# Regrouping the stores of the attention-plus-residual rows to DRAM ahead of the expert phase

A Trainium2 kernel in raw Bass, reviewed for correctness before it was run.

## The reference

~~~python
import numpy as np
import jax
import jax.numpy as jnp
def _softmax(x, axis=-1):
    return jax.nn.softmax(x, axis=axis)
def _gelu(x):
    return jax.nn.gelu(x, approximate=True)
def _silu(x):
    return jax.nn.silu(x)
def _sigmoid(x):
    return jax.nn.sigmoid(x)
def _layernorm(x, axis=-1, eps=1e-05):
    m = jnp.mean(x, axis=axis, keepdims=True)
    v = jnp.var(x, axis=axis, keepdims=True)
    return (x - m) / jnp.sqrt(v + eps)
def _scatter_add(tgt, idx, src, axis=0):
    return tgt.at[idx].add(src)
def _segment_sum(src, seg, n):
    return jax.ops.segment_sum(src, seg, n)
kernel_name = 'mk_prb_d1_jaxref_r4_950e2f'
def setup_inputs(seed: int=0):
    np.random.seed(seed)
    _w = jnp.asarray
    def _L0_attn_setup():
        import jax, jax.numpy as jnp
        import numpy as np
        B, S, E, H = (4, 512, 256, 16)
        HD = E // H
        key = jax.random.key(seed)
        ks = jax.random.split(key, 5)
        scale = 1.0 / np.sqrt(E)
        x = jax.random.normal(ks[0], (B, S, E), dtype=jnp.float32)
        Wqkv = jax.random.uniform(ks[1], (E, 3 * E), dtype=jnp.float32, minval=-scale, maxval=scale)
        bqkv = jax.random.uniform(ks[2], (3 * E,), dtype=jnp.float32, minval=-scale, maxval=scale)
        Wout = jax.random.uniform(ks[3], (E, E), dtype=jnp.float32, minval=-scale, maxval=scale)
        bout = jax.random.uniform(ks[4], (E,), dtype=jnp.float32, minval=-scale, maxval=scale)
        return {'x': x, 'Wqkv': Wqkv, 'bqkv': bqkv, 'Wout': Wout, 'bout': bout}
    _L0_attn_in = _L0_attn_setup()
    def _L0_ffn_setup():
        import jax, jax.numpy as jnp
        import numpy as np
        B, S, H, F, E = (4, 512, 256, 1024, 8)
        key = jax.random.key(seed)
        ks = jax.random.split(key, 8)
        s = 1.0 / np.sqrt(H)
        sf = 1.0 / np.sqrt(F)
        return {'x': jax.random.normal(ks[0], (B, S, H), jnp.float32), 'wr': jax.random.uniform(ks[1], (H, E), jnp.float32, -s, s), 'br': jax.random.uniform(ks[2], (E,), jnp.float32, -s, s), 'w1': jax.random.uniform(ks[3], (E, H, F), jnp.float32, -s, s), 'b1': jax.random.uniform(ks[4], (E, F), jnp.float32, -s, s), 'w2': jax.random.uniform(ks[5], (E, F, H), jnp.float32, -sf, sf), 'b2': jax.random.uniform(ks[6], (E, H), jnp.float32, -sf, sf)}
    _L0_ffn_in = _L0_ffn_setup()
    _d = {'L0_attn_x': _L0_attn_in['x'], 'L0_attn_Wqkv': _L0_attn_in['Wqkv'], 'L0_attn_bqkv': _L0_attn_in['bqkv'], 'L0_attn_Wout': _L0_attn_in['Wout'], 'L0_attn_bout': _L0_attn_in['bout'], 'L0_ffn_wr': _L0_ffn_in['wr'], 'L0_ffn_br': _L0_ffn_in['br'], 'L0_ffn_w1': _L0_ffn_in['w1'], 'L0_ffn_b1': _L0_ffn_in['b1'], 'L0_ffn_w2': _L0_ffn_in['w2'], 'L0_ffn_b2': _L0_ffn_in['b2']}
    _x0 = _d['L0_attn_x']
    _d['L0_attn_x'] = jax.random.normal(jax.random.fold_in(jax.random.key(seed), 1), (1, 4096, 256), dtype=_x0.dtype)
    del _x0
    return _d
def reference(L0_attn_x, L0_attn_Wqkv, L0_attn_bqkv, L0_attn_Wout, L0_attn_bout, L0_ffn_wr, L0_ffn_br, L0_ffn_w1, L0_ffn_b1, L0_ffn_w2, L0_ffn_b2):
    def _L0_attn_ref(x, Wqkv, bqkv, Wout, bout):
        import jax, jax.numpy as jnp
        import numpy as np
        B, S, E, H = (4, 512, 256, 16)
        HD = E // H
        b, s, e = x.shape
        qkv = x @ Wqkv + bqkv
        qkv = qkv.reshape(b, s, H, 3 * HD)
        q, k, v = (qkv[..., :HD], qkv[..., HD:2 * HD], qkv[..., 2 * HD:])
        scores = jnp.einsum('bqhd,bkhd->bhqk', q, k) / jnp.sqrt(jnp.float32(HD))
        attn = jax.nn.softmax(scores, axis=-1)
        out = jnp.einsum('bhqk,bkhd->bqhd', attn, v).reshape(b, s, e)
        return out @ Wout + bout
    def _L0_ffn_ref(x, wr, br, w1, b1, w2, b2):
        import jax, jax.numpy as jnp
        import numpy as np
        B, S, H, F, E = (4, 512, 256, 1024, 8)
        scores = jnp.einsum('bsh,he->bse', x, wr) + br
        expert_id = jnp.argmax(scores, axis=-1)
        h = jnp.einsum('bsh,ehf->ebsf', x, w1) + b1[:, None, None, :]
        h = jax.nn.gelu(h, approximate=False)
        y = jnp.einsum('ebsf,efh->ebsh', h, w2) + b2[:, None, None, :]
        one_hot = jax.nn.one_hot(expert_id, E, dtype=x.dtype)
        out = jnp.einsum('ebsh,bse->bsh', y, one_hot)
        return out
    x = L0_attn_x
    xn = _layernorm(x, axis=-1)
    x = x + _L0_attn_ref(xn, L0_attn_Wqkv, L0_attn_bqkv, L0_attn_Wout, L0_attn_bout) + _L0_ffn_ref(xn, L0_ffn_wr, L0_ffn_br, L0_ffn_w1, L0_ffn_b1, L0_ffn_w2, L0_ffn_b2)
    return x
_drawn_inputs = setup_inputs
def setup_inputs(seed=0):
    import zlib
    import numpy as np
    out = dict(_drawn_inputs(seed))
    spreads = {}
    factors = {'L0_attn_Wqkv': 6.394, 'L0_ffn_b1': 4.473, 'L0_ffn_b2': 3.143, 'L0_attn_bout': 3.301}
    for name, (base, spread) in spreads.items():
        noise = np.random.default_rng([zlib.crc32(name.encode()), seed]).standard_normal(out[name].shape)
        drawn = base * np.exp(spread * noise) if base else spread * noise
        out[name] = jnp.asarray(drawn.astype(out[name].dtype))
    for name, factor in factors.items():
        out[name] = (out[name] * factor).astype(out[name].dtype)
    return out
~~~

## The kernel before

This version passed the check below.

Parts that the change does not touch are left out, as marked.

~~~python
import concourse.bass as bass
from concourse import mybir
from contextlib import ExitStack
F32 = mybir.dt.float32
BF16 = mybir.dt.bfloat16
I32 = mybir.dt.int32
ACT = mybir.ActivationFunctionType
ALU = mybir.AluOpType
X_AXIS = mybir.AxisListType.X
P = 128
S = 4096
E = 256
H = 16
D = E // H
KH = E // P
TILES = S // P
EPS = 1e-5
PARTS = 3
SPLIT_ROWS = 6 * D
SHIFT_ROWS = SPLIT_ROWS + PARTS
QB = 512
NQB = S // QB
UNITS = H * NQB
QT = QB // P
KT = S // P
KCHUNK = 1024
NKC = S // KCHUNK
CHUNKS = QT * NKC
ITEMS = CHUNKS + 1
BATCH = 4
NBATCH = KT // BATCH
PV_LAG = 4
LATE = 1 + PV_LAG // BATCH
PBUFS = 16
STBUFS = 3
VCOL = 32
KBUFS = 3
DMA = 16
QUERY_GROUPS = ((0, 3, 0), (3, 2, 1), (5, 1, 2))
KEY_GROUPS = ((0, 3, 0), (3, 2, 0), (5, 1, 0))
N_EXPERTS = 8
F = 1024
FT = F // P
RB = 256
RT = RB // P
GBUFS = 4
BLOCKS = S // RB + N_EXPERTS - 1
SLOTS = BLOCKS * RB
COUNT_STEPS = S // RB
# ... lines 50 to 57 left out
def build(nc, x, w_qk, w_vr, b_qk, b_vr, w_out, b_out, w1, b1, w2, b2,
          c_ident, c_identb, c_before, c_ones, c_route, c_tokens, out):
    ctx = ExitStack()
    with ctx:
        def sb(name, shape, dtype=F32):
            return ctx.enter_context(nc.sbuf_tensor(name, shape, dtype))
        def sem(name):
            return ctx.enter_context(nc.semaphore(name))
        q_parts = nc.dram_tensor("q_parts", (H, PARTS, D, S), BF16).ap()
        k_parts = nc.dram_tensor("k_parts", (H, PARTS, D, S), BF16).ap()
        token_rows = nc.dram_tensor("token_rows", (S + 1, 2, E), F32).ap()
        slot_tokens = nc.dram_tensor("slot_tokens", (SLOTS, 1), I32).ap()
        x_sb = sb("x_sb", [P, TILES, E])
        wide = sb("wide", [P, TILES, E])
        big = sb("big", [P, KH * S])
# ... lines 73 to 118 left out
        rest = sb("rest", [P, 2, QT])
        max_parts = sb("max_parts", [P, PARTS * QT], BF16)
        max_rows = sb("max_rows", [PARTS * QT, 2, P], BF16)
        o_pairs = sb("o_pairs", [P, QT, 2, D + 1])
        o_sum = sb("o_sum", [P, QT, D + 1])
        inv_sum = sb("inv_sum", [P, QT])
        wqk_sb = sb("wqk_sb", [P, KH, 2 * E])
        wvr_sb = sb("wvr_sb", [P, KH, E + N_EXPERTS])
        wout_sb = sb("wout_sb", [P, KH, E])
        bqk_sb = sb("bqk_sb", [P, 4])
        bvr_sb = sb("bvr_sb", [P, E + N_EXPERTS])
        bout_sb = sb("bout_sb", [P, E])
        ident = sb("ident", [P, P])
        identb = sb("identb", [P, P], BF16)
        stats = sb("stats", [P, TILES, 6])
        mean_var = sb("mean_var", [P, TILES, 2])
        var_eps = sb("var_eps", [P, TILES])
        std = sb("std", [P, TILES])
        rstd = sb("rstd", [P, TILES])
        newton = sb("newton", [P, TILES])
        newton2 = sb("newton2", [P, TILES])
        w_flat = wide[:, :, :].rearrange("p t e -> p (t e)")
        qk_f32 = w_flat[:, 0:4 * 512].rearrange("p (m s) -> p m s", m=4)
        qk_rest = w_flat[:, 4 * 512:8 * 512].rearrange("p (m s) -> p m s", m=4)
        qk_stage = w_flat[:, 8 * 512:14 * 512].bitcast(BF16).rearrange("p (m a s) -> p m a s", m=4, a=PARTS)
        pv_sb = sb("pv_sb", [P, QB])
        o_cols = sb("o_cols", [P, QB])
        scores = sb("scores", [P, KT, N_EXPERTS])
        oT = sb("oT", [P, 2, KH, P])
        ring = ctx.enter_context(nc.psum_tensor("ring", [P, 2, 2, 512], F32))
        st = ctx.enter_context(nc.psum_tensor("st", [P, STBUFS, 512], F32))
        pv = ctx.enter_context(nc.psum_tensor("pv", [P, 512], F32))
        def bank(n):
            return ring[:, n // 2, n % 2, :]
        x_loaded = [sem(f"x_loaded{c}") for c in range(4)]
        w_loaded = sem("w_loaded")
        vec = sem("vec")
        var_ready = sem("var_ready")
        std_ready = sem("std_ready")
        xn_ready = sem("xn_ready")
        tr_ready = sem("tr_ready")
        tr_copied = sem("tr_copied")
        v_ready = sem("v_ready")
        v_copied = sem("v_copied")
        qk_ready = sem("qk_ready")
        qk_f32_ready = sem("qk_f32_ready")
        qk_copied = sem("qk_copied")
        rest_ready = sem("rest_ready")
        part2_ready = sem("part2_ready")
        part3_ready = sem("part3_ready")
        stored = [sem(f"stored{n}") for n in range(4)]
        sp_turns = sem("sp_turns")
        pool_turns = sem("pool_turns")
        k_first = sem("k_first")
        k_loaded = sem("k_loaded")
        qm_loaded = [sem(f"qm_loaded{n}") for n in range(2)]
        qe_loaded = [sem(f"qe_loaded{n}") for n in range(2)]
        ones_ready = sem("ones_ready")
        ring_full = sem("ring_full")
        ring_free = sem("ring_free")
        st_ready = sem("st_ready")
        exp_done = sem("exp_done")
        pv_done = sem("pv_done")
        pv_copied = sem("pv_copied")
        neg_ready = sem("neg_ready")
        pool_own = sem("pool_own")
        parts_ready = sem("parts_ready")
        inv_ready = sem("inv_ready")
        o_ready = sem("o_ready")
        aux_copied = sem("aux_copied")
        pairs_summed = sem("pairs_summed")
        out_scaled = sem("out_scaled")
        v_unit_ready = sem("v_unit_ready")
        bias_added = sem("bias_added")
        ot_ready = sem("ot_ready")
        ot_copied = sem("ot_copied")
        proj_ready = sem("proj_ready")
        proj_added = sem("proj_added")
        xn_stored = sem("xn_stored")
        one_hot_ready = sem("one_hot_ready")
        ranks_ready = sem("ranks_ready")
        ranks_copied = sem("ranks_copied")
        slots_ready = sem("slots_ready")
        zeroed = sem("zeroed")
        zeros_stored = sem("zeros_stored")
        now_ready = sem("now_ready")
        scattered = sem("scattered")
        slot_tok_loaded = sem("slot_tok_loaded")
        w_ready = [sem(f"w_ready{n}") for n in range(2)]
        gather_ready = sem("gather_ready")
        gathered = [sem(f"gathered{n}") for n in range(2)]
        xgT_ready = sem("xgT_ready")
        xgT_copied = sem("xgT_copied")
        h_ready = sem("h_ready")
        gelu_done = sem("gelu_done")
        y_ready = sem("y_ready")
        y_copied = sem("y_copied")
        y_stored = [sem(f"y_stored{n}") for n in range(2)]
        y_biased = sem("y_biased")
        sum_stored = sem("sum_stored")
        xv = x.rearrange("(t p) e -> p t e", p=P)
        CH = TILES // 4
        W_LOADS = 13
        W_BLOCK = 4 * DMA
        QK_LOADS = 3 * DMA
        QE_LOADS = 2 * QK_LOADS
        block = ctx.enter_context(nc.Block())
        @block.sync
        def _(sp):
            for c in range(4):
                sp.dma_start(x_sb[:, c * CH:(c + 1) * CH, :], xv[:, c * CH:(c + 1) * CH, :]).then_inc(x_loaded[c], 16)
            sp.dma_start(ident[:, :], c_ident).then_inc(w_loaded, 16)
            sp.dma_start(identb[:, :], c_identb).then_inc(w_loaded, 16)
            sp.dma_start(wvr_sb[:, :, :], w_vr.rearrange("(k p) n -> p k n", p=P)).then_inc(w_loaded, 16)
            sp.dma_start(bvr_sb[:, :], b_vr.partition_broadcast(P)).then_inc(w_loaded, 16)
            sp.dma_start(wqk_sb[:, :, :], w_qk.rearrange("(k p) n -> p k n", p=P)).then_inc(w_loaded, 16)
            sp.dma_start(bqk_sb[:, :], b_qk).then_inc(w_loaded, 16)
            sp.dma_start(wout_sb[:, :, :], w_out.rearrange("(k p) n -> p k n", p=P)).then_inc(w_loaded, 16)
            sp.dma_start(bout_sb[:, :], b_out.partition_broadcast(P)).then_inc(w_loaded, 16)
            sp.dma_start(before[:, :], c_before).then_inc(w_loaded, 16)
            sp.dma_start(ones[:, :], c_ones).then_inc(w_loaded, 16)
            sp.dma_start(route_c[:, :], c_route.partition_broadcast(P)).then_inc(w_loaded, 16)
            sp.dma_start(tokens[:, :], c_tokens).then_inc(w_loaded, 16)
            sp.dma_start(b1_all[:, :], b1).then_inc(w_loaded, 16)
            for c in range(4):
                sp.wait_ge(xn_ready, (c + 1) * CH)
                sp.dma_start(token_rows[0:S, 0, :].rearrange("(t p) e -> p t e", p=P)[:, c * CH:(c + 1) * CH, :],
                             xn[:, c * CH:(c + 1) * CH, :]).then_inc(xn_stored, 16)
            sp.wait_ge(zeroed, 2)
            for half in range(2):
                sp.dma_start(token_rows[S:S + 1, half, :], zero_row[:, :]).then_inc(zeros_stored, 16)
            sp.dma_start(slot_tokens.rearrange("(p c) o -> p (c o)", p=P), no_tokens[:, :]).then_inc(zeros_stored, 16)
            def store_parts(nc_, mt):
                dst = (q_parts, q_parts, k_parts, k_parts)[mt]
                h0 = 8 * (mt % 2)
                wait_alone(sp, part3_ready, 4 * nc_ + mt + 1, sp_turns)
                for part in range(PARTS):
                    sp.dma_start(dst[h0:h0 + 8, part, :, bass.ds(nc_ * 512, 512)],
                                 qk_stage[:, mt, part, :]).then_inc(stored[mt], 16)
            with sp.Fori(0, S // 512) as nc_:
                for mt in range(4):
                    store_parts(nc_, mt)
            for n in range(4):
                wait(sp, stored[n], S // 512 * PARTS * DMA)
            def load_keys(head, at, signal):
                for g, n, part in KEY_GROUPS:
                    sp.dma_start(keys[g * D:(g + n) * D, at:at + S],
                                 k_parts[head, part:part + n, :, :].rearrange("a d s -> (a d) s")).then_inc(signal, 16)
            def load_queries(unit, to, signal):
                src = q_parts[bass.ds((unit >> 3) & 15, 1), :, :, bass.ds((unit & 7) * QB, QB)]
                for g, n, part in QUERY_GROUPS:
                    one = src[:, part:part + 1, :, :].rearrange("h a d s -> (h a) d s")
                    sp.dma_start(to[g * D:(g + n) * D, :], one.to_broadcast([n, D, QB])).then_inc(signal, 16)
            load_keys(0, 0, k_first)
            load_queries(0, q_max[:, 0, :], qm_loaded[0])
            load_queries(1, q_max[:, 1, :], qm_loaded[1])
            load_keys(1, S, k_loaded)
            def step(i, t, keys_too=True, exp=True, ahead=True):
                s = 2 * i + t
                if keys_too:
                    wait_alone(sp, k_loaded, QK_LOADS + QK_LOADS * s, sp_turns)
                    wait_alone(sp, st_ready, KT * s, sp_turns)
                    eighth = (s & 7) * 512
                    slot = ((s >> 3) + 2) % KBUFS
                    for g, n, part in KEY_GROUPS:
                        sp.dma_start(keys[g * D:(g + n) * D, bass.ds(slot * S + eighth, 512)],
                                     k_parts[bass.ds(((s >> 3) + 2) & 15, 1), part:part + n, :, bass.ds(eighth, 512)]
                                     .rearrange("h a d s -> (h a d) s")).then_inc(k_loaded, 16)
                if exp:
                    wait_alone(sp, st_ready, KT * s, sp_turns)
                    load_queries(s + 1, q_exp[:, 1 - t, :], qe_loaded[1 - t])
                if ahead:
                    wait_alone(sp, ring_full, ring_base(s), sp_turns)
                    load_queries((s + 3) & 127, q_max[:, 1 - t, :], qm_loaded[1 - t])
                if exp:
                    wait(sp, aux_copied, s + 2)
                    for part in range(PARTS):
                        sp.dma_start(q_exp[SPLIT_ROWS + part:SPLIT_ROWS + part + 1, 1 - t, :]
                                     .rearrange("a (q c) -> a q c", q=QT),
                                     max_rows[part * QT:(part + 1) * QT, 1 - t, :]).then_inc(qe_loaded[1 - t], 16)
            wait(sp, ring_full, 16)
            load_queries(2, q_max[:, 0, :], qm_loaded[0])
            step(-1, 1, keys_too=False, ahead=False)
            step(0, 0)
            step(0, 1)
            with sp.Fori(1, TILES + 2) as i:
                step(i, 0)
                step(i, 1)
            sp.wait_ge(scattered, TILES * 16)
            sp.dma_start(slot_tok[:, :], slot_tokens.rearrange("(c p) o -> p (c o)", p=P),
                         allow_slow_non_contiguous=True).then_inc(slot_tok_loaded, 16)
            with sp.Fori(TILES + 2, 63) as i:
                step(i, 0)
                step(i, 1)
            step(63, 0, keys_too=False, ahead=False)
            wait(sp, k_loaded, QK_LOADS + QK_LOADS * 126)
            wait(sp, qm_loaded[0], QK_LOADS * 65)
            def load_expert(b, t):
                e = sp.value_load(block_expert[0:1, bass.ds(b, 1)], min_val=0, max_val=N_EXPERTS - 1)
                sp.dma_start(w1_sb[:, t, :, :], w1[bass.ds(e, 1), :, :, :].rearrange("x p k f -> (x p) k f")).then_inc(w_ready[t], 16)
                sp.dma_start(w2_sb[:, t, :, :], w2[bass.ds(e, 1), :, :, :].rearrange("x p f e -> (x p) f e")).then_inc(w_ready[t], 16)
                sp.dma_start(b1_sb[:, t, :], b1_all[:, bass.ds(e * FT, FT)]).then_inc(w_ready[t], 16)
                sp.dma_start(b2_sb[:, t, :], b2[bass.ds(e, 1), :].rearrange("x e -> (x e)").partition_broadcast(P)).then_inc(w_ready[t], 16)
            sp.wait_ge(v_unit_ready, UNITS)
            load_expert(0, 0)
            load_expert(1, 1)
            for c in range(4):
                wait(sp, proj_added, (c + 1) * CH)
                sp.dma_start(token_rows[0:S, 1, :].rearrange("(t p) e -> p t e", p=P)[:, c * CH:(c + 1) * CH, :],
                             x_sb[:, c * CH:(c + 1) * CH, :]).then_inc(sum_stored, 16)
            def expert_step(b, t):
                wait_alone(sp, y_copied, b + 1, sp_turns)
                load_expert(b + 2, t)
            with sp.Fori(0, (BLOCKS - 3) // 2) as i:
                expert_step(2 * i, 0)
                expert_step(2 * i + 1, 1)
            expert_step(BLOCKS - 3, 0)
        @block.tensor
        def _(pe):
            pe.wait_ge(w_loaded, W_LOADS * 16)
            def value_tile(kt):
                wait(pe, tr_copied, kt // 2 + 1)
                wait(pe, v_copied, kt - 2)
                for k in range(KH):
                    last = nc.tensor.matmul(st[:, kt % STBUFS, 0:E + N_EXPERTS], xnT[:, k, kt * P:(kt + 1) * P],
                                            wvr_sb[:, k, :], start=(k == 0), stop=(k == KH - 1))
                last.then_inc(v_ready, 1)
            for n in range(TILES // 2):
                pe.wait_ge(xn_ready, 2 * n + 2)
                wait(pe, tr_copied, n - 3)
                for k in range(KH):
                    for u in range(2):
                        last = nc.tensor.transpose(bank(n % 4)[:, (2 * k + u) * P:(2 * k + u + 1) * P],
                                                   xn[:, 2 * n + u, k * P:(k + 1) * P], ident[:, :])
                last.then_inc(tr_ready, 1)
            def qk_item(c, mt):
                wait(pe, qk_copied, 4 * c + mt - 3)
                for k in range(KH):
                    last = nc.tensor.matmul(bank(mt), wqk_sb[:, k, mt * P:(mt + 1) * P],
                                            xnT[:, k, bass.ds(c * 512, 512)], start=(k == 0), stop=(k == KH - 1))
                last.then_inc(qk_ready, 1)
            for mt in range(4):
                pe.wait_ge(tr_copied, TILES // 2 - 3 + mt)
                qk_item(0, mt)
            with pe.Fori(1, S // 512) as c:
                for mt in range(4):
                    qk_item(c, mt)
            for kt in range(TILES):
                value_tile(kt)
            pe.wait_ge(qk_copied, 32)
            pe.wait_ge(ones_ready, 3)
            def max_chunk(s, t, c, par, key0):
                if c == CHUNKS // 2 + 1:
                    wait(pe, aux_copied, s + 2)
                else:
                    wait(pe, ring_free, CHUNKS * (s + 2) + c - (1 if c != CHUNKS // 2 else 0))
                qt, kc = c // NKC, c % NKC
                for half in range(2):
                    last = nc.tensor.matmul(ring[:, par, half, :], q_max[0:SPLIT_ROWS, t, qt * P:(qt + 1) * P],
                                            keys[0:SPLIT_ROWS, bass.ds(key0 + kc * KCHUNK + half * 512, 512)],
                                            start=True, stop=True)
                last.then_inc(ring_full, 1)
            def aux(s, par, maxima, sums):
                wait(pe, ring_free, CHUNKS * (s + 2) + CHUNKS // 2 - 1 if not (isinstance(s, int) and s > 125) else CHUNKS * UNITS)
                wait(pe, aux_copied, s if isinstance(s, int) and s == UNITS else 0)
                if sums:
                    wait(pe, pv_copied, s)
                    for qt in range(QT):
                        last = nc.tensor.transpose(ring[:, par, 0, qt * P:(qt + 1) * P],
                                                   pv_sb[:, qt * P:(qt + 1) * P], ident[:, :])
                if maxima:
                    wait(pe, parts_ready, s + 2)
                    last = nc.tensor.transpose(ring[:, par, 1, :].bitcast(BF16)[0:PARTS * QT, 0:P],
                                               max_parts[:, :], identb[:, :])
                last.then_inc(ring_full, 1)
            def pv_batch(s, t, b):
                wait(pe, exp_done, KT * s + BATCH * (b + 1))
                if b == 0:
                    wait(pe, ranks_copied, 1)
                    wait(pe, pv_copied, s)
                    wait(pe, v_unit_ready, s + 1)
                for j in range(BATCH * b, BATCH * (b + 1)):
                    c = 32 * (j % 4)
                    last = nc.tensor.matmul(pv[c:c + VCOL, :], v_unit[:, t, j, :], probs[:, j % PBUFS, :],
                                            start=(j < 4), stop=(j >= KT - 4))
                last.then_inc(pv_done, 1)
            def step(i, t, maxima=True, exp=True, prev=True, aux_max=True, aux_sum=True, base=None):
                s = 2 * i + t
                base = ring_base(s) if base is None else base
                has_aux = aux_max or aux_sum
                if maxima:
                    wait(pe, qm_loaded[t], QK_LOADS * (i + 2))
                    wait(pe, k_first, QK_LOADS)
                    wait(pe, k_loaded, QK_LOADS if isinstance(s, int) and s < 2 else QK_LOADS * s)
                    max_keys = (((s + 2) >> 3) % KBUFS) * S
                if exp:
                    exp_keys = ((s >> 3) % KBUFS) * S
                    wait(pe, qe_loaded[t], QE_LOADS * (i + 1))
                k = 0
                first = (base % 2) if isinstance(base, int) else (1 + t) % 2
                for j in range(KT):
                    if exp:
                        if j == 0:
                            wait(pe, exp_done, KT * s - 1)
                        elif j == 1:
                            wait(pe, exp_done, KT * s)
                        elif j > 2:
                            wait(pe, exp_done, KT * s + j - 2)
                        nc.tensor.matmul(st[:, j % STBUFS, :], keys[0:SHIFT_ROWS, bass.ds(exp_keys + j * P, P)],
                                         q_exp[0:SHIFT_ROWS, t, :], start=True, stop=True).then_inc(st_ready, 1)
                    if maxima and j % 2 == 1:
                        max_chunk(s, t, j // 2, (first + k) % 2, max_keys)
# ... lines 431 to 452 left out
            END = ring_base(126)
# ... lines 454 to 458 left out
            def project(n):
                wait(pe, ot_copied, n + 1)
                wait(pe, proj_added, n - 1)
                for k in range(KH):
                    last = nc.tensor.matmul(bank(2 + n % 2)[:, 0:E], oT[:, n % 2, k, :], wout_sb[:, k, :],
# ... lines 464 to 504 left out
            def expert_step(i, u, ahead=True):
# ... lines 506 to 509 left out
                output(b, t)
            pe.wait_ge(proj_added, TILES)
            turn_block(0, 0)
            for u in range(GBUFS):
# ... lines 514 to 520 left out
        def _(act):
            for c in range(4):
                act.wait_ge(var_ready, c + 1)
                nc.scalar.activation(std[:, c * CH:(c + 1) * CH], var_eps[:, c * CH:(c + 1) * CH], ACT.Sqrt).then_inc(std_ready, 1)
            for n in range(TILES // 2):
                act.wait_ge(tr_ready, n + 1)
# ... lines 527 to 571 left out
            END = ring_base(126)
# ... lines 573 to 604 left out
        def _(dve):
# ... lines 606 to 610 left out
            def normalise(c):
                lo, hi = c * CH, (c + 1) * CH
                dve.wait_ge(std_ready, c + 1)
                chained(nc.vector.reciprocal(rstd[:, lo:hi], std[:, lo:hi]))
                chained(nc.vector.tensor_tensor(newton[:, lo:hi], rstd[:, lo:hi], rstd[:, lo:hi], ALU.mult))
                chained(nc.vector.tensor_tensor(newton2[:, lo:hi], newton[:, lo:hi], var_eps[:, lo:hi], ALU.mult))
                chained(nc.vector.tensor_scalar(newton[:, lo:hi], newton2[:, lo:hi], -0.5, 1.5, ALU.mult, ALU.add))
                chained(nc.vector.tensor_tensor(std[:, lo:hi], rstd[:, lo:hi], newton[:, lo:hi], ALU.mult))
                for n in range(lo, hi):
                    nc.vector.tensor_scalar(xn[:, n, :], x_sb[:, n, :], mean_var[:, n, 0:1], std[:, n:n + 1],
                                            ALU.subtract, ALU.mult).then_inc(xn_ready, 1)
            for c in range(4):
                lo, hi = c * CH, (c + 1) * CH
                dve.wait_ge(x_loaded[c], 16)
                for n in range(lo, hi):
                    ins = nc.vector.bn_stats(stats[:, n, :], x_sb[:, n, :])
                    ins.then_inc(vec, 1)
                    count[0] += 1
                dve.wait_ge(vec, count[0])
                for n in range(lo, hi):
                    ins = nc.vector.bn_aggr(mean_var[:, n, :], stats[:, n, :])
                    ins.then_inc(vec, 1)
                    count[0] += 1
                dve.wait_ge(vec, count[0])
                nc.vector.tensor_scalar(var_eps[:, lo:hi], mean_var[:, lo:hi, 1], EPS, None, ALU.add).then_inc(var_ready, 1)
                if c:
                    normalise(c - 1)
# ... lines 638 to 739 left out
            for n in range(TILES):
                dve.wait_ge(proj_ready, n + 1)
                nc.vector.tensor_tensor(x_sb[:, n, :], bank(2 + n % 2)[:, 0:E], x_sb[:, n, :], ALU.add).then_inc(proj_added, 1)
            def turned(b, t):
                wait(dve, xgT_ready, b + 1)
# ... lines 745 to 760 left out
            turned(0, 0)
            expert_step(0, 0)
            expert_step(0, 1)
            with dve.Fori(1, BLOCKS // 2) as i:
                expert_step(i, 0)
                expert_step(i, 1)
            expert_step(BLOCKS // 2, 0, ahead=False)
        @block.gpsimd
        def _(pool):
            nc.gpsimd.memset(no_tokens[:, :], S).then_inc(zeroed, 1)
            pool.wait_ge(zeroed, 1)
            nc.gpsimd.memset(zero_row[:, :], 0.0).then_inc(zeroed, 1)
            pool.wait_ge(zeroed, 2)
            nc.gpsimd.memset(keys[SPLIT_ROWS:SHIFT_ROWS, :], 1.0).then_inc(ones_ready, 1)
            pool.wait_ge(ones_ready, 1)
            nc.gpsimd.memset(v_unit[:, :, :, D:D + 1], 1.0).then_inc(ones_ready, 1)
            pool.wait_ge(ones_ready, 2)
            nc.gpsimd.memset(v_unit[:, :, :, D + 1:VCOL], 0.0).then_inc(ones_ready, 1)
            def qk_item(c, mt):
                n = 4 * c + mt
                wait(pool, part2_ready, n + 1)
                nc.gpsimd.tensor_tensor(qk_stage[:, mt, 2, :], qk_rest[:, mt, :], qk_stage[:, mt, 1, :], ALU.subtract).then_inc(part3_ready, 1)
            with pool.Fori(0, S // 512) as c:
                for mt in range(4):
                    qk_item(c, mt)
            pool.wait_ge(xn_ready, TILES)
            pool.wait_ge(w_loaded, W_LOADS * 16)
            def values(u, to):
                wait_alone(pool, pv_done, NBATCH * (u - 1), pool_turns)
                nc.gpsimd.tensor_copy(v_unit[:, to, :, 0:D], v_all[:, bass.ds((u >> 3) & 15, 1), :, :].rearrange("p h k d -> p (h k) d")).then_inc(v_unit_ready, 1)
            def step(i, t, sums=True):
                u = 2 * i + t + 1
                wait_alone(pool, neg_ready, u + 1, pool_turns)
                nm = neg_max[:, 1 - t, :]
                p = [max_parts[:, n * QT:(n + 1) * QT] for n in range(PARTS)]
                nc.gpsimd.tensor_copy(p[0], nm).then_inc(pool_own, 1)
                wait(pool, pool_own, 3 * u + 1)
                nc.gpsimd.tensor_tensor(rest[:, 0, :], nm, p[0], ALU.subtract).then_inc(pool_own, 1)
                wait_alone(pool, pool_own, 3 * u + 2, pool_turns)
                nc.gpsimd.tensor_copy(p[1], rest[:, 0, :]).then_inc(pool_own, 1)
                wait(pool, pool_own, 3 * u + 3)
                nc.gpsimd.tensor_tensor(p[2], rest[:, 0, :], p[1], ALU.subtract).then_inc(parts_ready, 1)
                values(u, 1 - t)
                if sums:
                    scale(u - 1)
            def scale(s):
                o = o_cols[:, :].rearrange("p (q g v) -> p q g v", q=QT, g=P // VCOL)[:, :, :, 0:D + 1]
                wait(pool, aux_copied, s + 2)
                nc.gpsimd.tensor_tensor(o_pairs[:, :, :, :], o[:, :, 0:2, :], o[:, :, 2:4, :], ALU.add).then_inc(pairs_summed, 1)
                wait(pool, pairs_summed, s)
                nc.gpsimd.tensor_tensor(o_sum[:, :, :], o_pairs[:, :, 0, :], o_pairs[:, :, 1, :], ALU.add).then_inc(o_ready, 1)
                if isinstance(s, int) and s == 1:
                    pool.wait_ge(xn_stored, 4 * 16)
                wait_alone(pool, inv_ready, s, pool_turns)
                u = s - 1
                nc.gpsimd.tensor_tensor(attn_out[:, bass.ds((u & 7) * QT, QT), bass.ds(((u >> 3) & 15) * D, D)],
                                        o_sum[:, :, 0:D], inv_sum[:, :].unsqueeze(2).to_broadcast([P, QT, D]), ALU.mult).then_inc(out_scaled, 1)
            pool.wait_ge(v_copied, TILES)
            step(-1, 1, sums=False)
            step(0, 0, sums=False)
            step(0, 1)
            pool.wait_ge(slots_ready, 1)
            pool.wait_ge(zeros_stored, 3 * 16)
            with pool.Fori(1, TILES + 1) as i:
                step(i, 0)
                nc.gpsimd.tensor_copy(slot_now[:, :], slots[:, bass.ds(i - 1, 1)]).then_inc(now_ready, 1)
                nc.gpsimd.tensor_copy(token_now[:, :], tokens[:, bass.ds(i - 1, 1)]).then_inc(now_ready, 1)
                wait_alone(pool, now_ready, 2 * i, pool_turns)
                nc.gpsimd.indirect_dma_start(out=slot_tokens, out_offset=bass.IndirectOffsetOnAxis(ap=slot_now[:, :], axis=0),
                                             in_=token_now[:, :], in_offset=None).then_inc(scattered, 16)
                step(i, 1)
                wait_alone(pool, scattered, DMA * i, pool_turns)
                tile_n = x_sb[:, bass.ds(i - 1, 1), :].rearrange("p n e -> p (n e)")
                nc.gpsimd.tensor_tensor(tile_n, tile_n, bout_sb[:, :], ALU.add).then_inc(bias_added, 1)
            with pool.Fori(TILES + 1, 63) as i:
                step(i, 0)
                step(i, 1)
            step(63, 0)
            scale(127)
            scale(128)
            def gather(b, u, i):
                t = u % 2
                wait_alone(pool, xgT_ready, b - 1, pool_turns)
                wait_alone(pool, y_copied, b - GBUFS + 1, pool_turns)
                wait_alone(pool, y_stored[t], RT * DMA * (i - 1), pool_turns)
                nc.gpsimd.tensor_copy(block_tokens[:, u, :], slot_tok[:, bass.ds(b * RT, RT)]).then_inc(gather_ready, 1)
                wait_alone(pool, gather_ready, b + 1, pool_turns)
                for r in range(RT):
                    nc.gpsimd.indirect_dma_start(out=rows_g[:, u, r, :, :].rearrange("p a e -> p (a e)"), out_offset=None,
                                                 in_=token_rows.rearrange("s a e -> s (a e)"),
                                                 in_offset=bass.IndirectOffsetOnAxis(ap=block_tokens[:, u, r:r + 1], axis=0)).then_inc(gathered[t], 16)
            def scatter(b, u):
                t = u % 2
                wait_alone(pool, y_copied, b + 1, pool_turns)
                for r in range(RT):
                    nc.gpsimd.indirect_dma_start(out=out, out_offset=bass.IndirectOffsetOnAxis(ap=block_tokens[:, u, r:r + 1], axis=0),
                                                 in_=y_sb[:, t, r, :], in_offset=None, bounds_check=S - 1, oob_is_err=False).then_inc(y_stored[t], 16)
            def blocks_of(i, count):
                for u in range(count):
                    gather(GBUFS * i + u + 2, (u + 2) % GBUFS, i * (GBUFS // 2) + (u + 2) // 2)
                    scatter(GBUFS * i + u, u)
            pool.wait_ge(slot_tok_loaded, 16)
            pool.wait_ge(sum_stored, 4 * 16)
            gather(0, 0, 0)
            gather(1, 1, 0)
            blocks_of(0, GBUFS)
            with pool.Fori(1, (BLOCKS - 2) // GBUFS) as i:
                blocks_of(i, GBUFS)
            blocks_of((BLOCKS - 2) // GBUFS, (BLOCKS - 2) % GBUFS)
            scatter(BLOCKS - 2, (BLOCKS - 2) % GBUFS)
            scatter(BLOCKS - 1, (BLOCKS - 1) % GBUFS)
            pool.wait_ge(y_stored[0], RT * DMA * (BLOCKS // 2 + 1))
            pool.wait_ge(y_stored[1], RT * DMA * (BLOCKS // 2))
def kernel(**inputs):
    import numpy as np
    import concourse.bacc as bacc
    from concourse.bass_utils import run_bass_kernel_spmd
    a = {n: np.asarray(v) for n, v in inputs.items()}
    wqkv = a["L0_attn_Wqkv"].reshape(E, H, 3, D)
    bqkv = a["L0_attn_bqkv"].reshape(H, 3, D)
    import ml_dtypes
    arrays = {
        "x": a["L0_attn_x"].reshape(S, E),
        "w_qk": np.concatenate([wqkv[:, :, n, :].reshape(E, E) for n in (0, 1)], axis=1),
        "w_vr": np.concatenate([wqkv[:, :, 2, :].reshape(E, E), a["L0_ffn_wr"]], axis=1),
        "b_qk": np.ascontiguousarray(np.concatenate([bqkv[:, n, :].reshape(E) for n in (0, 1)]).reshape(4, P).T),
        "b_vr": np.concatenate([bqkv[:, 2, :].reshape(E), a["L0_ffn_br"]]),
        "w_out": a["L0_attn_Wout"],
        "b_out": a["L0_attn_bout"],
        "w1": a["L0_ffn_w1"].reshape(N_EXPERTS, KH, P, F).transpose(0, 2, 1, 3),
        "b1": a["L0_ffn_b1"].reshape(N_EXPERTS * FT, P).T,
        "w2": a["L0_ffn_w2"].reshape(N_EXPERTS, FT, P, E).transpose(0, 2, 1, 3),
        "b2": a["L0_ffn_b2"],
        "c_ident": np.eye(P, dtype=np.float32),
        "c_identb": np.eye(P, dtype=ml_dtypes.bfloat16),
        "c_before": np.triu(np.ones((P, P), np.float32), 1),
        "c_ones": np.ones((P, P), np.float32),
        "c_route": np.concatenate([np.tile(RB * np.arange(COUNT_STEPS), N_EXPERTS), N_EXPERTS - np.arange(N_EXPERTS),
                                   np.arange(BLOCKS)]).astype(np.float32),
        "c_tokens": np.arange(S, dtype=np.int32).reshape(TILES, P).T,
    }
    arrays = {n: np.ascontiguousarray(v) for n, v in arrays.items()}
    nc = bacc.Bacc("TRN2", target_bir_lowering=False, num_devices=1)
    args = [nc.dram_tensor(n, v.shape, mybir.dt.from_np(v.dtype), kind="ExternalInput").ap() for n, v in arrays.items()]
    out = nc.dram_tensor("out", (S, E), F32, kind="ExternalOutput").ap()
    build(nc, *args, out)
    r = run_bass_kernel_spmd(nc, [arrays], core_ids=[0])
    return r.results[0]["out"].reshape(1, S, E)
~~~

## The change

Before the expert phase, the sync engine copies the finished residual sums from `x_sb` into the second half of `token_rows`, from which Pool later gathers rows by token. The change lists the tile ranges in `SUM_STORES` and cuts the last quarter into six tiles and two. Most of that quarter can then leave while the last two projections are still being added, and the store that remains before the first gather is short. Pool's wait is derived from the length of the list.

~~~diff
--- before.py
+++ after.py
@@ -217,8 +217,9 @@
         y_biased = sem("y_biased")
         sum_stored = sem("sum_stored")
         xv = x.rearrange("(t p) e -> p t e", p=P)
         CH = TILES // 4
+        SUM_STORES = ((0, CH), (CH, 2 * CH), (2 * CH, 3 * CH), (3 * CH, TILES - 2), (TILES - 2, TILES))
         W_LOADS = 13
         W_BLOCK = 4 * DMA
         QK_LOADS = 3 * DMA
         QE_LOADS = 2 * QK_LOADS
@@ -321,12 +322,12 @@
                 sp.dma_start(b2_sb[:, t, :], b2[bass.ds(e, 1), :].rearrange("x e -> (x e)").partition_broadcast(P)).then_inc(w_ready[t], 16)
             sp.wait_ge(v_unit_ready, UNITS)
             load_expert(0, 0)
             load_expert(1, 1)
-            for c in range(4):
-                wait(sp, proj_added, (c + 1) * CH)
-                sp.dma_start(token_rows[0:S, 1, :].rearrange("(t p) e -> p t e", p=P)[:, c * CH:(c + 1) * CH, :],
-                             x_sb[:, c * CH:(c + 1) * CH, :]).then_inc(sum_stored, 16)
+            for lo, hi in SUM_STORES:
+                wait(sp, proj_added, hi)
+                sp.dma_start(token_rows[0:S, 1, :].rearrange("(t p) e -> p t e", p=P)[:, lo:hi, :],
+                             x_sb[:, lo:hi, :]).then_inc(sum_stored, 16)
             def expert_step(b, t):
                 wait_alone(sp, y_copied, b + 1, sp_turns)
                 load_expert(b + 2, t)
             with sp.Fori(0, (BLOCKS - 3) // 2) as i:
@@ -859,9 +860,9 @@
                 for u in range(count):
                     gather(GBUFS * i + u + 2, (u + 2) % GBUFS, i * (GBUFS // 2) + (u + 2) // 2)
                     scatter(GBUFS * i + u, u)
             pool.wait_ge(slot_tok_loaded, 16)
-            pool.wait_ge(sum_stored, 4 * 16)
+            pool.wait_ge(sum_stored, len(SUM_STORES) * 16)
             gather(0, 0, 0)
             gather(1, 1, 0)
             blocks_of(0, GBUFS)
             with pool.Fori(1, (BLOCKS - 2) // GBUFS) as i:
~~~

## The check

The check is the build for the chip, then a run in the instruction-level simulator with its race detector on. The run must end, and the outputs must be finite and agree with the reference within bounds. The ways it can end:

A. it passes
B. a data race: two accesses to the same memory (SBUF, PSUM or DRAM) that nothing orders, a PSUM bank conflict among them
C. a semaphore race: a wait that different increments can meet, or an increment or clear that is not ordered with a wait and can change what the wait sees
D. deadlock or hang: instructions wait on each other for ever, whether the build finds the cycle, the simulator stops, or the run times out
E. NaN or inf turns up in an output or on the way
F. wrong values: finite, but they differ from the reference by more than the check allows
G. a read of memory that was never written or still holds another tile's data, or an access out of bounds
H. the build refuses the kernel: no space, an operand or instruction that the hardware rules do not allow, or a check of the builder such as low-precision accumulation
I. the chip stops the program with an error

## The review, before the run

**Ranges.** `TILES` is 4096/128 = 32 and `CH` is 8. `SUM_STORES` is therefore (0,8), (8,16), (16,24), (24,30), (30,32). The ranges are adjacent, do not overlap and cover all 32 tiles. No row of `token_rows[0:S, 1, :]` is missed, and none is written twice.

**x_sb, DVE against the store.** DVE writes tile n in place with `nc.vector.tensor_tensor(x_sb[:, n, :], ..., ALU.add).then_inc(proj_added, 1)`, in order n = 0..31. SP does `wait(sp, proj_added, hi)` before it reads tiles `lo:hi`.
- The fourth store waits for 30 and reads tiles 24..29. DVE may then be writing tiles 30 and 31, which are other bytes of each partition.
- The fifth store waits for 32 and reads tiles 30 and 31.
- Using `hi` as the count is right, because `hi` increments mean tiles 0..hi-1 are complete. Only DVE is seen to raise `proj_added`, so no other increment can stand in.

**Earlier writers of x_sb.** Pool's bias add on `tile_n` precedes the projection adds and is unchanged. Each store still follows the DVE add of every tile it reads, so it inherits the same ordering.

**sum_stored.** Five DMAs add 16 each, so the final value is 80. Pool waits on `len(SUM_STORES) * 16` = 80. The Trainium skill's DMA page (DMA: Bandwidth & Descriptors) warns that intermediate values on a semaphore shared by DMAs in flight prove nothing. Here only the full total is awaited, so all five must have landed. A leftover 64 would have been a real fault, since partial completions of all five could meet it; this wait was updated.

**token_rows, store against gather.** The gathers read both halves of a row.
- The second half is covered by the wait for 80, which stands before `gather(0, 0, 0)`.
- The first half is covered by `pool.wait_ge(xn_stored, 4 * 16)`. That loop still issues four stores.
- The padding row S is covered by `zeros_stored` at 48, and is untouched.
- The two new stores write rows 3072..3839 and 3840..4095, which are disjoint in DRAM.

**Deadlock.** SP's extra wait, for 30, is met by DVE on the way to 32. The projection adds wait on `proj_ready`, and the visible PE code in `project` waits on `ot_copied` and `proj_added`, not on `sum_stored`. Both `load_expert` calls come before the stores as before. `expert_step` on SP still starts after the last store is issued, and Pool's wait on `sum_stored` needs only those stores. No cycle appears.

**Shapes and build rules.** The new transfers are [128, 6, 256] and [128, 2, 256] fp32. They have the same partition-first form and contiguous 1 KiB last dimension as the old [128, 8, 256]. Descriptor counts are small. `SUM_STORES` is a plain tuple defined after `CH` and before either block reads it. `lo` and `hi` are static integers and clash with nothing visible in the sync block.

**Turn counters.** The stores use `wait`, not `wait_alone`, so no visible use of `sp_turns` changes.

**Numerics.** The same bytes go to the same addresses, with no arithmetic or dtype change.

**Least trusted place.** Some lines are left out, and another engine there could wait on `sum_stored` with the old total of 64 before reusing `x_sb`. No visible line does. The natural consumers of the expert phase follow `gathered`, which follows Pool's wait for 80. The remaining risk is small.

Chances: A 95%, B 1.5%, C 1%, D 1%, E 0.2%, F 0.5%, G 0.3%, H 0.4%, I 0.1%.

Forecast: A

## The result

The version passed the check.

## Which parts matter

Each of these was run through the same check:

- the change without its part at lines 325 to 328 (from `for c in range(4):`) of the kernel before: deadlocked ("DeadlockException: Deadlock detected! / simulate(): machine quiescent with 23 timeline(s) still parked — deadlock: /   core 0 I-3092: parked on DeviceAcquire { device: Engine { engine: PE, component: WAIT_STAGE }, role: OTHER, parts: DeviceParts { mask: 65535, mode: 0 } }")
- the change without its part at lines 863 to 863 (from `pool.wait_ge(sum_stored, 4 * 16)`) of the kernel before: failed with a semaphore race ("SemaphoreRace: Pool (I-6091) waits for semaphore $176 sum_stored >= 64, which can be met by SP (I-761) (incremented it to 16), SP (I-763) (incremented it to 32), SP (I-765) (incremented it to 48), SP (I-767) (incremented it to 64) and also by SP (I-763) (incremented it to 32), SP (I-765) (incremented it to 48), SP (I-767) (incremented it to 64), SP (I-769) (incremented it to 80): on hardware the wait may pass after either.")

## Why

The change holds because the ranges, the waits before each store and Pool's total agree with one another. Two runs with a part left out show that the number of stores and Pool's total must move together.

**Store count against Pool's wait.** On SP, `for lo, hi in SUM_STORES:` issues five DMAs, each with `.then_inc(sum_stored, 16)`, so the semaphore ends at 80. On Pool, `pool.wait_ge(sum_stored, len(SUM_STORES) * 16)` asks for 80, and it stands before `gather(0, 0, 0)`. Only the sum of all five stores reaches 80.

- Four stores with a wait for 80: this is the run without the part at lines 325 to 328. In SP's program the four stores come after `load_expert(1, 1)` and before the `expert_step` loop. They raise `sum_stored` to 64, and no later SP line shown raises it. In Pool's program the wait for 80 comes before the first gather. Pool therefore waits for an increment that SP never issues, and the expert phase, which needs the gathered rows, stalls behind it. The run ended with "machine quiescent with 23 timeline(s) still parked". The only parked instruction printed is on PE, and its source line is not given. That Pool's wait is the root follows from the arithmetic.
- Five stores with a wait for 64: this is the run without the part at line 863. The tool reported that `sum_stored >= 64` can be met by the first four stores and also by the last four, and that "on hardware the wait may pass after either". Some store may then still be in flight when Pool gathers from `token_rows`.

**Reading x_sb while DVE still writes it.** DVE adds tile n in place and does `.then_inc(proj_added, 1)`, in order over 32 tiles. Each store is preceded by `wait(sp, proj_added, hi)`, and `hi` increments mean that tiles 0 to `hi - 1` are done. The fourth store waits for 30 and reads tiles 24 to 29, while DVE may still write tiles 30 and 31, which are other bytes. The fifth waits for 32 and reads those two. Waiting on `lo`, or on the old (c + 1) * CH with c = 2 (24), ahead of the fourth store would leave its reads unordered with DVE's writes (not run).

**Coverage.** With `CH` = 8 and `TILES` = 32, the ranges are 0–8, 8–16, 16–24, 24–30 and 30–32. They meet exactly. A gap would leave the second half of some rows of `token_rows` unwritten for the gathers to read, and an overlap would write the same DRAM rows from two unordered DMAs (neither run).

**The other half of a row.** The store loop of the normalised rows still runs four times, and `pool.wait_ge(xn_stored, 4 * 16)` still asks for four. Raising that wait to five stores as well would have asked for an increment that never comes (not run).

**Not settled.** No run shows whether the split saves time, or whether 30 is the best place to cut. The body of `wait` is among the lines left out. Here it is taken to behave like `wait_ge`, and the pass agrees with that.

## On a chip

The DMA page of the Trainium skill says that intermediate semaphore values prove nothing about which bytes have landed, while full increments do; waiting for all 80 respects that, so this wait gives no reason to expect a different result on a chip. Whether the earlier start of the six-tile store gains any time is left open, since nothing shown times it.

## The review in hindsight

The forecast was right. The deciding step was to add up both sides of `sum_stored`: "Five DMAs add 16 each, so the final value is 80", against Pool's `len(SUM_STORES) * 16`. The review also said that "A leftover 64 would have been a real fault, since partial completions of all five could meet it", and the run that kept 64 failed with a semaphore race on that wait. The tool's two alternatives there are whole stores, the first four or the last four, rather than partial ones, but the cause is the same.

The check of `hi` against the tiles each store reads was sound too, and the pass agrees with it.

The review did not work out the mirror slip, four stores with a wait for 80, which is the deadlock that the other run shows. It did not need that for its forecast, because both sides had been changed.

## What to carry to other kernels

When a transfer is split or merged, recount every wait on its semaphore. A total left too low is a semaphore race where the DMAs may be in flight together, because different subsets of them can meet it; a total that the increments never reach waits for ever. Deriving the wait from the same list that drives the loop, as `len(SUM_STORES) * 16` does, keeps the two in step. Where several DMAs that may be in flight together share one semaphore, a value below their full sum does not show which of them have landed.
